# A change to a kernel

A Trainium2 kernel in raw Bass. Each change is traced through the code before it is run; then its result is given, and at the end why.

## The inputs

From the reference program:

~~~python
kernel_name = 'mk_adaln_d2_jaxref_r4_1f09a2'
~~~

The reference program's inputs, by name, type and shape:

~~~text
L0_attn_x: float32 [8, 512, 256]
L0_attn_W_ret: float32 [256, 256]
L0_attn_b_ret: float32 [256]
L0_attn_ln1_scale: float32 [256]
L0_attn_ln1_bias: float32 [256]
L0_attn_W1: float32 [256, 1024]
L0_attn_b1: float32 [1024]
L0_attn_W2: float32 [1024, 256]
L0_attn_b2: float32 [256]
L0_attn_ln2_scale: float32 [256]
L0_attn_ln2_bias: float32 [256]
L0_ffn_gate_w: float32 [256, 8]
L0_ffn_w1: float32 [8, 256, 128]
L0_ffn_b1: float32 [8, 128]
L0_ffn_w2: float32 [8, 128, 256]
L0_ffn_b2: float32 [8, 256]
L0_c: float32 [8, 256]
L0_wmod: float32 [256, 1536]
L1_attn_q_w: float32 [256, 256]
L1_attn_q_b: float32 [256]
L1_attn_k_w: float32 [256, 256]
L1_attn_k_b: float32 [256]
L1_attn_v_w: float32 [256, 256]
L1_attn_v_b: float32 [256]
L1_attn_o_w: float32 [256, 256]
L1_attn_o_b: float32 [256]
L1_attn_qn_scale: float32 [256]
L1_attn_kn_scale: float32 [256]
L1_ffn_sg_w: float32 [512, 256]
L1_ffn_su_w: float32 [512, 256]
L1_ffn_sd_w: float32 [256, 512]
L1_ffn_router_w: float32 [8, 256]
L1_ffn_routing_bias: float32 [8]
L1_ffn_wg: float32 [8, 512, 256]
L1_ffn_wu: float32 [8, 512, 256]
L1_ffn_wd: float32 [8, 256, 512]
L1_c: float32 [8, 256]
L1_wmod: float32 [256, 1536]
~~~

## The kernel

This version passes the check below. Parts that the changes do not touch are left out, as marked.

~~~python
from contextlib import ExitStack
import concourse.bass as bass
from concourse import mybir
F32 = mybir.dt.float32
F32R = mybir.dt.float32r
BF16 = mybir.dt.bfloat16
I32 = mybir.dt.int32
ALU = mybir.AluOpType
ACT = mybir.ActivationFunctionType
AX = mybir.AxisListType.X
P = 128
B, S, D = 8, 512, 256
NT = S // P
KC = D // P
F0 = 1024
MC = F0 // P
E = 8
# ... lines 18 to 20 left out
SA, CA, SB, CB = range(4)
# ... lines 22 to 37 left out
        last = pe.matmul(out, left(i), right(j), start=n == 0, stop=n == len(steps) - 1)
# ... lines 39 to 41 left out
class Core:
    def __init__(self, nc, ctx):
        self.nc, self.ctx, self.part_sems = nc, ctx, None
        self.x = self.sb("x", [P, B, NT, D])
        self.hT_store = self.sb("hT", [P, B, KC, S])
        self.hT = self.hT_store[:].rearrange("p b k s -> p k b s")
        self.logits = self.sb("logits", [P, B, NT, E])
# ... lines 49 to 51 left out
        self.mod = self.sb("mod", [P, 2, 4, KC, B])
# ... lines 53 to 66 left out
    def sem(self, name):
        sem = self.nc.alloc_semaphore(name)
# ... lines 69 to 79 left out
class Modulation:
    def __init__(self, c, layer, silu_c, w, rows, sign, ps):
        self.c, self.nc, self.layer = c, c.nc, layer
        n = f"mod{layer}_"
# ... lines 84 to 109 left out
    def keep_columns(self, dve):
        dve.wait_ge(self.mod_done, 1)
        m = self.ps[:, 0, 0:4 * KC * B].rearrange("p (i k b) -> p i k b", i=4, k=KC)
        for i in range(4):
            self.nc.vector.tensor_scalar(self.c.mod[:, self.layer, i], m[:, i], 1.0 if i in (CA, CB) else 0.0, None,
                                         ALU.add).then_inc(self.kept, 1)
    def keep_rows(self, dve):
        dve.wait_ge(self.gates_done, 1)
        g, sign, rows = self.ps[0:B, 1, :], self.sign, self.rows
        self.nc.vector.tensor_scalar(sign, g, 0.0, 2.0, ALU.is_ge, ALU.mult).then_inc(self.sign_done, 1)
        dve.wait_ge(self.sign_done, 1)
        self.nc.vector.tensor_scalar(sign, sign, -1.0, None, ALU.add).then_inc(self.sign_done, 1)
        dve.wait_ge(self.sign_done, 2)
        self.nc.vector.tensor_tensor(rows, g, sign, ALU.mult).then_inc(self.size_done, 1)
        dve.wait_ge(self.size_done, 1)
        self.nc.vector.scalar_tensor_tensor(out=rows, in0=rows, scalar=0.25, in1=sign, op0=ALU.max,
                                            op1=ALU.mult).then_inc(self.rows_done, 1)
# ... lines 127 to 182 left out
class Chooser:
    def __init__(self, c, ctx, name, batches):
# ... lines 185 to 195 left out
        self.logits, self.coef = (v[:, lo:hi].rearrange("p b t e -> p (b t) e") for v in (c.logits, c.coef))
# ... lines 197 to 201 left out
    def coefficients(self, dve):
# ... lines 203 to 205 left out
        nc.vector.tensor_reduce(self.peak[:], self.logits, AX, ALU.max)
        dve.drain()
        nc.vector.tensor_tensor(self.shifted[:], self.logits, self.spread(self.peak), ALU.subtract).then_inc(
# ... lines 209 to 222 left out
def retention_part(c, a, front):
    nc = c.nc
    with ExitStack() as ctx:
# ... lines 226 to 252 left out
        mod_rows, mod_sign = c.hT[0:B, 0, 7], c.hT[0:B, 1, 7]
# ... lines 254 to 273 left out
        next_done, nextT_done = c.sem("next_done"), c.sem("nextT_done")
        next_h_done, hT_kept = c.sem("next_h_done"), c.sem("hT_kept")
        logits_done, logits_kept, sums_read = c.sem("logits_done"), c.sem("logits_kept"), c.sem("sums_read")
# ... lines 277 to 284 left out
        with nc.Block() as block:
# ... lines 286 to 311 left out
            def _(pool):
# ... lines 313 to 327 left out
                def keep_hT(b):
                    pool.wait_ge(c.start, 1)
                    pool.wait_ge(next_h_done, b + 1)
                    nc.gpsimd.tensor_copy(c.hT[:, :, b, :], h_next[:]).then_inc(hT_kept, 1)
# ... lines 332 to 367 left out
            def _(pe):
# ... lines 369 to 417 left out
                def next_by_feature(b):
                    pe.wait_ge(next_done, b + 1)
                    transposes(nc.tensor, c, tp_ps, xn_x).then_inc(nextT_done, 1)
                def route(b):
                    pe.wait_ge(next_h_done, b + 1)
                    for t in range(NT):
                        for k in range(KC):
                            last = nc.tensor.matmul(tp_ps[:, 0, t * E:(t + 1) * E], h_next[:, k, t * P:(t + 1) * P],
                                                    gate_w[:, k, :], start=k == 0, stop=k == KC - 1)
                    last.then_inc(logits_done, 1)
                def iteration(b, first=False, final=False):
# ... lines 429 to 436 left out
                    if not first:
                        route(b - 1)
# ... lines 439 to 442 left out
                    if not final:
                        if not first:
                            pe.wait_ge(logits_kept, b)
# ... lines 446 to 469 left out
            def _(act):
                def modulate_x(b, to, *ks):
                    for k in ks:
                        act.wait_ge(c.start, 1)
                        nc.scalar.activation(to[:, k, :], tp_ps[:, k, :], ACT.Identity,
                                             bias=c.mod[:, 0, SA, k, bass.ds(b, 1)],
                                             scale=c.mod[:, 0, CA, k, bass.ds(b, 1)]).then_inc(h0_done, 1)
                def sigmoids(b):
                    for m in range(KC):
                        act.wait_ge(ret_done, KC * b + m + 1)
                        nc.scalar.activation(sig[:, m, :], ret_ps[:, m, :], ACT.Sigmoid,
                                             bias=b_ret[:, m:m + 1]).then_inc(sig_done, 1)
                def scale_h1(b):
                    act.wait_ge(n1T_done, b + 1)
                    for to in (h, h1_parts[:, HEAD]):
                        for k in range(KC):
                            last = nc.scalar.activation(to[:, k, :], tp_ps[:, k, :], ACT.Identity,
                                                        bias=ln1_bias[:, k:k + 1], scale=ln1_scale[:, k:k + 1])
                    last.then_inc(h1_done, 1)
                def gelu(b, ms):
                    for m in ms:
# ... lines 491 to 493 left out
                        nc.scalar.activation(g[:, m % G_BUFS, :], in_ps[:, m % 2, :], ACT.Gelu_apprx_tanh,
                                             bias=b_in[:, m:m + 1])
                        nc.scalar.activation(hidden[:, HEAD, m, :], in_ps[:, m % 2, :], ACT.Gelu_apprx_tanh,
                                             bias=b_in[:, m:m + 1]).then_inc(g_done, 1)
                def tail(b):
# ... lines 499 to 502 left out
                    for k in range(KC):
                        last = nc.scalar.activation(h_next[:, k, :], tp_ps[:, k, :], ACT.Identity,
                                                    bias=c.mod[:, 0, SB, k, bass.ds(b, 1)], scale=c.mod[:, 0, CB, k, bass.ds(b, 1)])
# ... lines 506 to 546 left out
            def _(dve):
# ... lines 548 to 613 left out
                def normalise_next(b, x_made):
                    dve.wait_ge(xT_done, x_made)
                    norm_next.apply(dve, b, xn_x, x_tile(b), next_done)
                def keep_logits(b):
                    dve.wait_ge(c.start, 1)
                    dve.wait_ge(logits_done, b + 1)
                    nc.vector.tensor_copy(c.logits[:, b], tp_ps[:, 0, 0:NT * E].rearrange("p (t e) -> p t e", t=NT)
                                          ).then_inc(logits_kept, 1)
                def iteration(b, first=False, final=False, x_left=True):
# ... lines 623 to 639 left out
                    if not first:
                        keep_logits(b - 1)
# ... lines 642 to 660 left out
                mods[0].keep_rows(dve)
# ... lines 662 to 676 left out
                mods[1].keep_rows(dve)
# ... lines 678 to 688 left out
def weight_splitter(c, ctx, name, weights):
# ... lines 690 to 694 left out
    def load(sp):
        for n, (view, split, scale) in enumerate(weights):
            if scale is not None:
                sp.dma_start(scales[n][:], scale).then_inc(loaded[n], 16)
            sp.dma_start(raw[n][:], view).then_inc(loaded[n], 16)
    def split(pool):
        n_scaled = 0
        for n, (view, to, scale) in enumerate(weights):
            pool.wait_ge(loaded[n], 16 if scale is None else 32)
            if scale is not None:
# ... lines 705 to 729 left out
def gelu_experts_part(c, front, load_next_weights, next_weights):
    nc = c.nc
    with ExitStack() as ctx:
# ... lines 733 to 752 left out
        (tables_set, head_done, h_split, coef_done, coefT_done, coefT_kept, bias_done, acc_set, up_done,
         g_done, hidden_split, down_done, acc_done, y_done, x_done, xn_done, xT_done, next_done, squares_done, kept, rms_done) = (
            c.sem("e0_" + n) for n in
            ("tables_set head_done h_split coef_done coefT_done coefT_kept bias_done acc_set up_done "
             "g_done hidden_split down_done acc_done y_done x_done xn_done xT_done next_done squares_done kept rms_done").split())
        with nc.Block() as block:
# ... lines 759 to 788 left out
            def _(pe):
# ... lines 790 to 826 left out
                def sum_squares(b):
                    pe.wait_ge(next_done, b + 1)
# ... lines 829 to 836 left out
                def route_last():
                    pe.wait_ge(last_h_done, KC)
                    for t in range(NT):
                        for k in range(KC):
                            last = nc.tensor.matmul(tp_ps[:, 0, t * E:(t + 1) * E], c.hT[:, k, B - 1, t * P:(t + 1) * P],
                                                    front.gate_w[:, k, :], start=k == 0, stop=k == KC - 1)
                    last.then_inc(last_logits_done, 1)
                def iteration(b, first=False, final=False):
                    for e in range(E):
# ... lines 846 to 849 left out
                        elif e == 4:
# ... lines 851 to 854 left out
                        elif e == 6:
# ... lines 856 to 873 left out
            def _(act):
                def head_of_h(b):
# ... lines 876 to 878 left out
                    nc.scalar.activation(h_parts[:, HEAD], c.hT[:, :, b, :], ACT.Identity).then_inc(head_done, 1)
                def keep_coefT(b):
# ... lines 881 to 883 left out
                    nc.scalar.activation(coefT[:], tp_ps[0:E, 0, :], ACT.Identity).then_inc(coefT_kept, 1)
                def gelu(b, e):
# ... lines 886 to 888 left out
                    nc.scalar.activation(g[:, e % 2, :], up_ps[:, e % 2, :], ACT.Gelu, bias=b_up[:, e:e + 1])
                    nc.scalar.activation(hidden[:, HEAD, e % 2, :], up_ps[:, e % 2, :], ACT.Gelu,
                                         bias=b_up[:, e:e + 1]).then_inc(g_done, 1)
                def set_acc(b, first):
# ... lines 893 to 895 left out
                    nc.scalar.activation(acc[:].rearrange("p t d -> p (t d)"), tp_ps[:].rearrange("p n s -> p (n s)"),
                                         ACT.Identity).then_inc(acc_set, 1)
                def modulate(b, k):
                    act.wait_ge(c.start, 1)
                    act.wait_ge(xT_done, b + 1)
                    shift, scale = c.mod[:, 1, SA, k, bass.ds(b, 1)], c.mod[:, 1, CA, k, bass.ds(b, 1)]
                    nc.scalar.activation(c.hT[:, k, b, :], tp_ps[:, k, :], ACT.Identity, bias=shift, scale=scale)
                    last = nc.scalar.activation(squares[:, k, :], tp_ps[:, k, :], ACT.Square, bias=shift, scale=scale)
                    if k == KC - 1:
                        last.then_inc(next_done, 1)
                def head_of_up(n):
                    lo, hi = (KC * e for e in CHUNKS[n])
                    nc.scalar.activation(w_up[:, HEAD, lo:hi], front.raw_up[:, lo:hi], ACT.Identity).then_inc(up_heads, 1)
                def head_of_down(n):
                    lo, hi = CHUNKS[n]
                    nc.scalar.activation(w_down[:, HEAD, lo:hi], front.raw_down[:, lo:hi], ACT.Identity).then_inc(down_heads, 1)
                def modulate_last(k):
                    act.wait_ge(last_turned, 1)
                    nc.scalar.activation(c.hT[:, k, B - 1, :], tp_ps[:, k, :], ACT.Identity,
                                         bias=c.mod[:, 0, SB, k, B - 1:B], scale=c.mod[:, 0, CB, k, B - 1:B]
                                         ).then_inc(last_h_done, 1)
                def iteration(b, first=False, final=False):
                    for e in range(E):
# ... lines 919 to 923 left out
                        elif first and e == 1:
                            head_of_up(2)
                        elif first and e == 2:
                            head_of_down(2)
                        elif first and e in (5, 6):
# ... lines 929 to 945 left out
            def _(dve):
                def rest_of_h(b):
                    dve.wait_ge(head_done, b + 1)
                    nc.vector.tensor_tensor(h_parts[:, REST], c.hT[:, :, b, :], h_parts[:, HEAD].bitcast(F32),
# ... lines 950 to 1001 left out
                def keep_last_logits():
                    dve.wait_ge(last_logits_done, 1)
                    nc.vector.tensor_copy(c.logits[:, B - 1], tp_ps[:, 0, 0:NT * E].rearrange("p (t e) -> p t e", t=NT)
                                          ).then_inc(last_logits_kept, 1)
                TAIL = {0: update_x, 1: moments, 2: normalise, 6: keep_sums}
                def iteration(b, first=False, final=False):
                    rest_hidden(b, 0)
                    for e in range(E):
# ... lines 1010 to 1013 left out
                        elif first and e == 1:
                            rest_of_up(2)
                        elif first and e == 2:
# ... lines 1017 to 1024 left out
                        elif first and e == 6:
# ... lines 1026 to 1039 left out
class Dispatch:
    def __init__(self, c, ctx):
# ... lines 1042 to 1053 left out
        self.earlier, self.every = cut(P, ("q",)), cut(P, ("q",))
# ... lines 1055 to 1062 left out
        (self.set, self.probs_done, self.weights_done, self.chosen_done, self.ranked, self.placed, self.rows_made,
         self.rows_kept, self.tagged, self.padded) = (
            c.sem("ds_" + v) for v in ("set probs_done weights_done chosen_done ranked placed rows_made "
                                       "rows_kept tagged padded").split())
# ... lines 1067 to 1083 left out
    def probabilities(self, act, b):
        if b:
            act.wait_ge(self.chosen_done, b)
        self.nc.scalar.activation(self.probs[:], self.c.logits[:, b], ACT.Sigmoid).then_inc(self.probs_done, 1)
    def choose(self, dve, b):
# ... lines 1089 to 1092 left out
        for t in range(NT):
# ... lines 1094 to 1096 left out
            if t == 1:
                nc.vector.tensor_tensor(self.c.logits[:, b], self.chosen[:],
# ... lines 1099 to 1103 left out
    def rank(self, pe, b, to):
        pe.wait_ge(self.chosen_done, b + 1)
        nc = self.nc
        nc.tensor.matmul(to, self.earlier[:], self.c.coef[:, b].rearrange("p t e -> p (t e)"), start=True, stop=False)
        nc.tensor.matmul(to, self.every[:], self.pm[:, NT * b:NT * (b + 1)].rearrange("p t e -> p (t e)"),
                         start=False, stop=True).then_inc(self.ranked, 1)
    def place_tokens(self, dve, b, at):
        nc, tiles = self.nc, slice(NT * b, NT * (b + 1))
        dve.wait_ge(self.ranked, b + 1)
        nc.vector.tensor_tensor(self.place[:], at.rearrange("p (t e) -> p t e", e=E), self.c.coef[:, b], ALU.mult)
        dve.drain()
        nc.vector.tensor_reduce(self.low[:], self.place[:], AX, ALU.min)
        nc.vector.tensor_reduce(self.total[:], self.place[:], AX, ALU.add)
        dve.drain()
        nc.vector.tensor_scalar(self.slots[:, 0, tiles], self.low[:], BIG, None, ALU.add)
        nc.vector.scalar_tensor_tensor(out=self.slots[:, 1, tiles], in0=self.total[:], scalar=BIG, in1=self.low[:],
                                       op0=ALU.add, op1=ALU.subtract).then_inc(self.placed, 1)
    def make_rows(self, pe, b, half, to):
        for t in (2 * half, 2 * half + 1):
            for k in range(KC):
                at = (t % 2 * KC + k) * P
                last = pe.transpose(to[:, at:at + P], self.c.hT[:, k, b, t * P:(t + 1) * P], self.c.ident[:])
        last.then_inc(self.rows_made, 1)
    def keep_rows(self, act, b, half, at):
        act.wait_ge(self.set, self.SET)
        if b >= 2:
            act.wait_ge(self.scattered[b % 2], self.PER_BATCH * (b // 2))
        act.wait_ge(self.rows_made, 2 * b + half + 1)
        self.nc.scalar.activation(self.rows[:, b % 2, 2 * half:2 * half + 2, 0:D], at.rearrange("p (t d) -> p t d", d=D),
                                  ACT.Copy).then_inc(self.rows_kept, 1)
    def tag(self, pool, b):
# ... lines 1135 to 1138 left out
        self.nc.gpsimd.tensor_copy(self.rows[:, b % 2, :, D:D + E], c.logits[:, b])
# ... lines 1140 to 1142 left out
        pool.wait_ge(self.rows_kept, 2 * (b + 1))
        pool.wait_ge(self.placed, b + 1)
    def scatter(self, pool, b, n):
        t, which = n // 2, n % 2
        at = NT * b + t
        pool.indirect_dma_start(self.c.slots_dram, bass.IndirectOffsetOnAxis(ap=self.slots[:, which, at:at + 1], axis=0),
                                self.rows[:, b % 2, t, :], None).then_inc(self.scattered[b % 2], 16)
# ... lines 1150 to 1165 left out
def attention_part(c, a, tables, ds, w_qk, w_v, w_o):
# ... lines 1167 to 1172 left out
    with ExitStack() as ctx:
# ... lines 1174 to 1195 left out
        a_ps = c.psum("at_a_ps", 2, ctx)
        sc_ps = c.psum("at_sc_ps", QUAD, ctx)
        o_ps = c.psum("at_o_ps", 2, ctx)
        tables_loaded = tables.loaded
        (tables_set, strips_set, head_done, h_split, qk_done, v_done, qk_scaled, v_kept,
         cos_done, rot_done, sin_done, qT_done, kT_done, q_head_done, k_head_done, qT_kept, kT_kept, v_placed, score_done, sig_done,
         av_done, raw_kept, turned_done, denom_done, inv_done, heads_done, oT_done, o_head_done, o_split, proj_done, gated,
         x_biased, x_done, xn_done, xT_done, next_done, logits_done, logits_kept, gb_done) = (
            c.sem("at_" + n) for n in
            ("tables_set strips_set head_done h_split qk_done v_done qk_scaled v_kept "
             "cos_done rot_done sin_done qT_done kT_done q_head_done k_head_done qT_kept kT_kept v_placed score_done sig_done "
             "av_done raw_kept turned_done denom_done inv_done heads_done oT_done o_head_done o_split proj_done gated "
             "x_biased x_done xn_done xT_done next_done logits_done logits_kept gb_done").split())
        N_TABLES = 16 * tables.LOADS
        def heads_of(v):
# ... lines 1211 to 1217 stand in the diff
            return a_ps[:, which, :]
        def pair_of(b, quad):
            return (2 * b + quad // 2) % 3
        def pairs(b):
            return {0: slice(0, 2), 1: slice(0, 3, 2), 2: slice(1, 3)}[b % 3]
        def stretches(b):
            if b % 3 == 1:
                return (slice(0, 2), slice(0, 2)), (slice(2, 4), slice(4, 6))
            first = b % 3
            return ((slice(0, 4), slice(first, first + 4)),)
        def in_bank(b, quad):
            return (quad + 2) % QUADS if b % 3 == 1 else quad
# ... lines 1230 to 1239 left out
        with nc.Block() as block:
# ... lines 1241 to 1256 left out
            def _(pool):
# ... lines 1258 to 1264 left out
                def times_cos(b, t):
                    if t >= 2 or not is_first(b):
                        pool.wait_ge(rot_done, NT * b + t - 1)
                    pool.wait_ge(qk_scaled, NT * b + t + 1)
                    nc.gpsimd.tensor_tensor(heads_of(rotated[:, t % 2, :]), heads_of(qk[:, t % 2, :]),
                                            cos[:, t, :].unsqueeze(1).broadcast_to([P, 2 * H, HD]),
                                            ALU.mult).then_inc(cos_done, 1)
                def place_values(b, par, early=False):
                    pool.wait_ge(v_kept, 2 * (b + 1))
                    if not early:
                        pool.wait_ge(av_done, UNITS * (b - 1))
                    pool.sem_inc(c.passed, 1)
                    nc.gpsimd.tensor_copy(
                        v_ones[:, par, :, 0:H * VW].rearrange("p t (h w) -> p t h w", w=VW)[:, :, :, 0:HD],
                        rows_by_token(b).rearrange("p t (h d) -> p t h d", d=HD)).then_inc(v_placed, 1)
                def scatter(b, n, unit=None):
                    if b >= 3:
                        if unit is not None:
                            pool.wait_ge(sig_done, UNITS * b + unit)
                        ds.scatter(pool, b - 3, n)
                def iteration(b, par, past, coming, early=False):
                    if coming:
# ... lines 1287 to 1304 stand in the diff
                    scatter(b, 5, 11)
                    if coming:
                        times_cos(b + 1, 3)
                    scatter(b, 6, 13)
                    scatter(b, 7, 15)
                pool.memset(eps[:], LN_EPS)
                pool.memset(ones[:], 1.0)
                pool.memset(v_ones[:], 1.0).then_inc(tables_set, 1)
                pool.wait_ge(tables_set, 1)
                norm_last.invert(pool, 0)
                pool.memset(sign[:], 1.0)
                pool.memset(odd[:], 1.0).then_inc(strips_set, 1)
# ... lines 1317 to 1324 left out
                for t in range(NT):
                    times_cos(0, t)
                pool.wait_ge(last_kept, 1)
                nc.gpsimd.tensor_tensor(c.inv_rms[:, B - 1], c.mean_square[:, B - 1], c.neg_half[:, 0:NT], ALU.pow
                                        ).then_inc(last_kept, 1)
                iteration(0, 0, False, True, early=True)
                ds.set_tables(pool)
                for b in range(1, B):
                    iteration(b, b % 2, True, b < B - 1)
                bias_x(B - 1)
            @block.tensor
            def _(pe):
                def values(b, *ts):
                    for t in ts:
# ... lines 1339 to 1349 stand in the diff
                    last.then_inc(v_done, 1)
# ... lines 1351 to 1358 stand in the diff
                            [(lambda i, k=k: h_parts[:, i, k, t * P:(t + 1) * P], lambda j, k=k: w_qk[:, j, k, :])
                             for k in range(KC)]).then_inc(qk_done, 1)
                def by_feature(b, t, which):
                    kept = (qT_kept, kT_kept)[which]
                    pe.wait_ge(rot_done, NT * b + t + 1)
                    if is_first(b):
                        if which and t >= 2:
                            pe.wait_ge(kept, t - 1)
                    elif t % 2:
                        pe.wait_ge(kept, NT * b + t)
                    elif which:
                        pe.wait_ge(qk_scaled, NT * b + t + 2)
# ... lines 1371 to 1397 left out
                    pe.wait_ge(sig_done, UNITS * b + u + 1)
                    for m in range(QUAD):
                        at = (QUAD * quad + m) * VW
                        last = nc.tensor.matmul(o_ps[MW * m:MW * (m + 1), quad % 2, :], v_ones[:, par, k, at:at + MW],
                                                wide[:, u % 2, m * S:(m + 1) * S], start=k == 0, stop=k == NT - 1)
                    last.then_inc(av_done, 1)
                def quad_by_token(b, quad):
                    pe.wait_ge(raw_kept, QUADS * b + quad + 1)
                    for t in range(NT):
                        last = nc.tensor.transpose(o_ps[:, quad % 2, t * P:(t + 1) * P],
                                                   o_raw[:, t * P:(t + 1) * P], c.ident[:])
# ... lines 1409 to 1414 stand in the diff
                def project(b, *ts):
                    for t in ts:
                        if t == 0:
                            pe.wait_ge(o_split, b + 1)
                        last = product(nc.tensor, rows_of(a_ps, t),
                                       [(lambda i, k=k: o_parts[:, i, k, t * P:(t + 1) * P],
                                         lambda j, k=k: w_o[:, j, k, :]) for k in range(KC)])
                    if t == NT - 1:
                        last.then_inc(proj_done, 1)
                def next_by_feature(b, coming):
                    if coming:
                        pe.wait_ge(qT_kept, NT * (b + 3))
# ... lines 1427 to 1437 stand in the diff
                    for u in range(UNITS):
                        if u + 1 < UNITS:
# ... lines 1440 to 1458 stand in the diff
                                project(b - 1, 0, 1)
                            elif u == 7:
# ... lines 1461 to 1482 stand in the diff
                                    pe.wait_ge(gated, b)
                                by_feature(b + 1, u - 8, 0)
                                by_feature(b + 1, u - 8, 1)
                            elif u in (10, 11):
                                queries_keys(b + 1, u - 8)
# ... lines 1488 to 1493 stand in the diff
                transposes(nc.tensor, c, o_ps, xn_last).then_inc(last_turned, 1)
                for t in range(NT):
                    queries_keys(0, t)
                by_feature(0, 0, 0)
                by_feature(0, 0, 1)
                by_feature(0, 1, 0)
                by_feature(0, 1, 1)
                pe.wait_ge(last_h_done, 1)
                pe.wait_ge(tables_set, 1)
                for t in range(NT):
                    for k in range(KC):
# ... lines 1505 to 1516 left out
                ds.make_rows(pe, B - 3, 1, sc_ps[:, 0, :])
                quad_by_token(B - 1, QUADS - 1)
                ds.make_rows(pe, B - 2, 0, sc_ps[:, 1, :])
                ds.make_rows(pe, B - 2, 1, sc_ps[:, 2, :])
                pe.wait_ge(logits_kept, B - 1)
                pe.wait_ge(ds.placed, B - 2)
                pe.wait_ge(ds.rows_kept, 2 * (B - 3) + 1)
# ... lines 1524 to 1526 left out
            def _(act):
                def head_of_h(b):
# ... lines 1529 to 1531 left out
                    nc.scalar.activation(h_parts[:, HEAD], c.hT[:, :, b, :], ACT.Copy).then_inc(head_done, 1)
                def sigmoids(b, u):
# ... lines 1534 to 1536 left out
                    nc.scalar.activation(wide[:, u % 2, :], sc_ps[:].rearrange("p n s -> p (n s)"),
                                         ACT.Sigmoid, scale=float(HD) ** -0.5).then_inc(sig_done, 1)
                def heads_by_feature(b, t):
                    cols = slice(t * P, (t + 1) * P)
                    act.wait_ge(qT_done, NT * b + t + 1)
                    nc.scalar.activation(in_pairs(qT[:, HEAD])[:, pairs(b), :, cols], by_pairs(strips_bank(b, t, 0)), ACT.Identity,
                                         scale=sign[:, 0:1]).then_inc(q_head_done, 1)
                    act.wait_ge(kT_done, NT * b + t + 1)
                    nc.scalar.activation(in_pairs(kT[:])[:, pairs(b), :, cols], by_pairs(strips_bank(b, t, 1)), ACT.Copy
                                         ).then_inc(k_head_done, 1)
                def output_head(b):
                    act.wait_ge(oT_done, b + 1)
                    nc.scalar.activation(o_parts[:, HEAD], a_ps[:], ACT.Copy).then_inc(o_head_done, 1)
                def modulate(b, ks=range(KC)):
# ... lines 1551 to 1561 stand in the diff
                        if past and u == 5:
                            output_head(b - 1)
                        if coming and u in (9, 10, 13, 14):
                            heads_by_feature(b + 1, {9: 0, 10: 1, 13: 2, 14: 3}[u])
                        if past and u == 15:
                            modulate(b - 1, range(1) if coming else range(KC))
                        if b >= 2 and u == 0:
# ... lines 1569 to 1577 stand in the diff
                    act.wait_ge(last_turned, 1)
                    for k in range(KC):
                        shift, scale = c.mod[:, 1, SA, k, B - 1:B], c.mod[:, 1, CA, k, B - 1:B]
                        nc.scalar.activation(c.hT[:, k, B - 1, :], o_ps[:, k, :], ACT.Identity, bias=shift, scale=scale)
                        last = nc.scalar.activation(last_squares[:, k, :], o_ps[:, k, :], ACT.Square, bias=shift, scale=scale)
                    last.then_inc(last_h_done, 1)
                head_of_h(0)
                nc.scalar.activation(spare[:], c.neg_half[:, 0:1], ACT.Sigmoid)
                modulate_last()
                act.wait_ge(strips_set, 2)
                for t in range(NT):
                    heads_by_feature(0, t)
# ... lines 1590 to 1592 left out
                ds.keep_rows(act, B - 3, 0, a_ps[:, 1, :])
                ds.keep_rows(act, B - 3, 1, sc_ps[:, 0, :])
                output_head(B - 1)
                act.wait_ge(logits_kept, B - 1)
                ds.probabilities(act, B - 2)
                ds.keep_rows(act, B - 2, 0, sc_ps[:, 1, :])
                ds.keep_rows(act, B - 2, 1, sc_ps[:, 2, :])
            @block.vector
            def _(dve):
                def rest_of_h(b):
                    dve.wait_ge(head_done, b + 1)
                    nc.vector.tensor_tensor(h_parts[:, REST], c.hT[:, :, b, :], h_parts[:, HEAD].bitcast(F32),
                                            ALU.subtract).then_inc(h_split, 1)
                def rotate(b, t):
# ... lines 1607 to 1609 left out
                    nc.vector.scalar_tensor_tensor(out=qk[:, buf, :], in0=bank(b, t),
                                                   scalar=c.inv_rms[:, b, t:t + 1], in1=qk_bias[:], op0=ALU.mult,
                                                   op1=ALU.add).then_inc(qk_scaled, 1)
                    dve.wait_ge(qk_scaled, NT * b + t + 1)
# ... lines 1614 to 1649 left out
                def keep_values(b, half):
                    dve.wait_ge(v_done, 2 * b + half + 1)
                    nc.vector.tensor_tensor(rows_by_token(b)[:, 2 * half:2 * half + 2, :], a_ps[:, half, :].rearrange("p (t d) -> p t d", t=2),
                                            v_bias[:].unsqueeze(1).broadcast_to([P, 2, D]), ALU.add).then_inc(v_kept, 1)
# ... lines 1654 to 1669 left out
                def output_rest(b):
                    dve.wait_ge(o_head_done, b + 1)
                    nc.vector.tensor_tensor(o_parts[:, REST], a_ps[:], o_parts[:, HEAD].bitcast(F32),
                                            ALU.subtract).then_inc(o_split, 1)
                def gate_rows(b):
                    dve.wait_ge(c.constants, 48)
                    dve.wait_ge(proj_done, b + 1)
                    nc.vector.tensor_tensor(rows_by_token(b), a_ps[:].rearrange("p n (t d) -> p (n t) d", d=D),
                                            c.gate[:, b, :].unsqueeze(1).broadcast_to([P, NT, D]),
                                            ALU.mult).then_inc(gated, 1)
                def update_x(b):
                    dve.wait_ge(c.start, 1)
                    dve.wait_ge(gated, b + 1)
                    dve.wait_ge(x_biased, b + 1)
                    nc.vector.tensor_tensor(c.x[:, b], c.x[:, b], rows_by_token(b), ALU.add).then_inc(x_done, 1)
                def moments(b):
                    dve.wait_ge(c.start, 1)
                    dve.wait_ge(x_done, b + 1)
                    norm.gather(lambda t: c.x[:, b, t, :])
# ... lines 1689 to 1712 stand in the diff
                        rotate(n, 1)
                    keep_quad(b, 0)
                    if coming:
                        add_turned(n, 0)
                    if past:
                        output_rest(p)
                    divide_quad(b, 0)
                    if coming:
                        add_turned(n, 1)
                    if past:
                        gate_rows(p)
                        update_x(p)
                    keep_quad(b, 1)
                    if coming:
# ... lines 1727 to 1729 left out
                    if coming:
                        keep_by_feature(n, 1)
                    divide_quad(b, 1)
                    if coming:
                        rotate(n, 2)
                        add_turned(n, 2)
                        rotate(n, 3)
                    keep_quad(b, 2)
                    if coming:
                        add_turned(n, 3)
                        keep_by_feature(n, 2)
                    if past:
                        normalise(p)
                    if coming:
                        keep_by_feature(n, 3)
                    if b >= 2:
                        ds.choose(dve, b - 2)
                    divide_quad(b, 2)
# ... lines 1748 to 1755 stand in the diff
                norm_last.apply(dve, 0, xn_last, lambda t: c.x[:, B - 1, t, :], last_rows_done)
                dve.wait_ge(tables_loaded, N_TABLES)
                keep_values(0, 0)
                keep_values(0, 1)
                rotate(0, 0)
                rotate(0, 1)
                add_turned(0, 0)
                add_turned(0, 1)
                rotate(0, 2)
                rotate(0, 3)
                dve.wait_ge(strips_set, 2)
                keep_by_feature(0, 0)
# ... lines 1768 to 1783 left out
def silu_experts_part(c, ds, a, out):
# ... lines 1785 to 1794 left out
    with ExitStack() as ctx:
# ... lines 1796 to 1830 left out
        (w_head_done, w_split, h_head_done, h_split, gate_done, up_done, silu_done, gu_done, hidden_head_done,
         hidden_split, down_done, down_read, shared_added, gated, summed, tables_set, counted, listed, turned,
         taken, y_done, added, x_done, stored, router_loaded, last_added, xn_done, xT_done, next_done, logits_done,
         logits_kept) = (
            c.sem("e1_" + n) for n in
            ("w_head_done w_split h_head_done h_split gate_done up_done silu_done gu_done hidden_head_done "
             "hidden_split down_done down_read shared_added gated summed tables_set counted listed turned "
             "taken y_done added x_done stored router_loaded last_added xn_done xT_done next_done logits_done "
             "logits_kept").split())
# ... lines 1840 to 1850 left out
        with nc.Block() as block:
# ... lines 1852 to 1917 left out
            def _(pool):
# ... lines 1919 to 1928 left out
                for k in range(LATE * 2 * NT):
# ... lines 1930 to 1934 left out
                    ds.scatter(pool, b, k % (2 * NT))
# ... lines 1936 to 1944 left out
            def _(pe):
                def last_by_feature():
                    pe.wait_ge(ds.placed, B - 1)
                    pe.wait_ge(xn_done, 1)
                    transposes(nc.tensor, c, tp_ps, last_rows).then_inc(xT_done, 1)
                def route_last():
                    pe.wait_ge(router_loaded, 32)
                    pe.wait_ge(next_done, 1)
                    for t in range(NT):
                        for k in range(KC):
                            last = nc.tensor.matmul(route_ps[:, t * E:(t + 1) * E], c.hT[:, k, B - 1, t * P:(t + 1) * P],
                                                    router_w[:, k, :], start=k == 0, stop=k == KC - 1)
                    last.then_inc(logits_done, 1)
                def beside_first(i):
                    if i == 1:
                        ds.rank(pe, B - 2, rank_ps)
                def beside_second(i):
                    if i == 1:
                        route_last()
                        ds.make_rows(pe, B - 1, 0, tp_ps[:, 1, :])
                    elif i == 3:
                        pe.wait_ge(ds.rows_kept, 2 * B - 1)
                        ds.make_rows(pe, B - 1, 1, tp_ps[:, 1, :])
                def count_tokens():
                    pe.wait_ge(ds.rows_kept, 2 * B)
                    ds.rank(pe, B - 1, rank_ps)
# ... lines 1971 to 2041 left out
                pe.wait_ge(ds.placed, B)
# ... lines 2043 to 2056 left out
            def _(act):
# ... lines 2058 to 2063 left out
                def head_of_h(b):
                    nc.scalar.activation(h_parts[:, HEAD], c.hT[:, :, b, :], ACT.Copy).then_inc(h_head_done, 1)
# ... lines 2066 to 2088 left out
                def modulate_last():
                    act.wait_ge(xT_done, 1)
                    for k in range(KC):
                        last = nc.scalar.activation(c.hT[:, k, B - 1, :], tp_ps[:, k, :], ACT.Identity,
                                                    bias=c.mod[:, 1, SB, k, B - 1:B], scale=c.mod[:, 1, CB, k, B - 1:B])
                    last.then_inc(next_done, 1)
                def beside_second(i):
                    if i == 1:
                        ds.keep_rows(act, B - 1, 0, tp_ps[:, 1, :])
                        act.wait_ge(logits_kept, 1)
                        ds.probabilities(act, B - 1)
                    elif i == 3:
                        ds.keep_rows(act, B - 1, 1, tp_ps[:, 1, :])
# ... lines 2102 to 2109 left out
                def scale_rows(j, buf, first=False):
# ... lines 2111 to 2114 left out
                    for t in range(TT):
                        last = nc.scalar.activation(y[:, buf, t, :], down_ps[:, buf, t * D:(t + 1) * D], ACT.Copy,
                                                    scale=row_coef[:, buf, t:t + 1])
# ... lines 2118 to 2161 left out
            def _(dve):
# ... lines 2163 to 2166 left out
                def rest_of_h(n, b):
                    dve.wait_ge(h_head_done, n + 1)
                    nc.vector.tensor_tensor(h_parts[:, REST], c.hT[:, :, b, :], h_parts[:, HEAD].bitcast(F32),
# ... lines 2170 to 2254 left out
                def sums_beside_first(i):
                    if i == 2:
                        gate_sums(0)
                    elif i == 3:
# ... lines 2259 to 2286 left out
                def beside_step_0(i):
# ... lines 2288 to 2291 left out
                    elif i == 1:
                        ds.place_tokens(dve, B - 2, rank_ps)
                    elif i == 2:
                        norm.apply(dve, 0, last_rows, lambda t: c.x[:, B - 1, t, :], xn_done)
                def beside_step_1(i):
                    if i == 1:
                        dve.wait_ge(logits_done, 1)
                        nc.vector.tensor_tensor(c.logits[:, B - 1], route_ps.rearrange("p (t e) -> p t e", t=NT),
                                                router_bias[:].unsqueeze(1).broadcast_to([P, NT, E]),
                                                ALU.add).then_inc(logits_kept, 1)
                    elif i == 2:
# ... lines 2303 to 2347 left out
                ds.place_tokens(dve, B - 1, rank_ps)
# ... lines 2349 to 2375 left out
        ds = Dispatch(c, ctx)
# ... lines 2377 to 2423 left out
        both = np.stack([gate.T, up.T]).reshape(2, KC, P, 2, 2 * P).transpose(2, 3, 1, 0, 4).reshape(P, -1)
# ... lines 2425 to 2446 left out
~~~

## The check

Each version is built for the chip and then run in the instruction-level simulator with its race detector on. The run must end, and the outputs must be finite and agree with the reference within bounds. A version can fail by a data race, a semaphore race, a deadlock, NaN or inf, wrong values, a read of memory that it has not written, or a refusal by the build. The simulator fills memory that was never written with NaN and refuses most reads of bytes that still belong to an earlier tile.

## Change 1, to the kernel above

~~~diff
--- before.py
+++ after.py
@@ -1211,7 +1211,8 @@
             return v.rearrange("p (h d) -> p h d", d=HD)
         def bank(b, t):
             return sc_ps[:, t - 2, :] if is_first(b) and t >= 2 else a_ps[:, t % 2, :]
-        ranks = a_ps[:, 0, 2 * NT * E:3 * NT * E]
+        def ranks(bank):
+            return a_ps[:, bank, 2 * NT * E:3 * NT * E]
         def strips_bank(b, t, which):
             if is_first(b):
                 return sc_ps[:, 2 + t % 2, :] if which else bank(b, t)
@@ -1287,18 +1288,17 @@
                         place_values(b + 1, 1 - par, early)
                     if coming:
                         times_cos(b + 1, 0)
+                        times_cos(b + 1, 1)
                     if b >= 3:
                         ds.tag(pool, b - 3)
                     scatter(b, 0)
-                    if coming:
-                        times_cos(b + 1, 1)
-                    scatter(b, 1, 5)
                     if past:
                         bias_x(b - 1)
+                    scatter(b, 1, 6)
                     scatter(b, 2, 7)
                     if past:
                         norm.invert(pool, b - 1)
-                    scatter(b, 3, 8)
+                    scatter(b, 3, 9)
                     scatter(b, 4, 10)
                     if coming:
                         times_cos(b + 1, 2)
@@ -1339,11 +1339,11 @@
                         if t == 0:
                             pe.wait_ge(h_split, b + 1)
                             if b >= 3:
-                                pe.wait_ge(logits_kept, b - 2)
-                            if b >= 4:
-                                pe.wait_ge(ds.placed, b - 3)
+                                pe.wait_ge(next_done, KC * (b - 3) + 1)
+                        if t == 2 and b >= 3:
+                            pe.wait_ge(logits_kept, b - 2)
                         if t == 2 and b >= 4:
-                            pe.wait_ge(ds.rows_kept, 2 * (b - 4) + 1)
+                            pe.wait_ge(ds.placed, b - 3)
                         last = product(nc.tensor, rows_of(a_ps, t),
                                        [(lambda i, k=k: h_parts[:, i, k, t * P:(t + 1) * P], lambda j, k=k: w_v[:, j, k, :])
                                         for k in range(KC)])
@@ -1351,8 +1351,6 @@
                 def queries_keys(b, t):
                     if t < 2:
                         pe.wait_ge(v_kept, 2 * b + t + 1)
-                    if t == 1 and b >= 4:
-                        pe.wait_ge(ds.rows_kept, 2 * (b - 3))
                     if t >= 2 and not is_first(b):
                         pe.wait_ge((qT_kept, kT_kept)[t - 2], NT * b + 2)
                     product(nc.tensor, bank(b, t),
@@ -1409,6 +1407,8 @@
                     last.then_inc(turned_done, 1)
                 def output_by_feature(b, coming):
                     pe.wait_ge(heads_done, QUADS * (b + 1))
+                    if b >= 2 and b < B - 1:
+                        pe.wait_ge(ds.rows_kept, 2 * (b - 1))
                     if coming:
                         pe.wait_ge(qk_scaled, NT * (b + 2) + 2)
                     transposes(nc.tensor, c, a_ps, rows_by_token(b)).then_inc(oT_done, 1)
@@ -1427,11 +1427,11 @@
                         pe.wait_ge(kT_kept, NT * (b + 3))
                     pe.wait_ge(xn_done, b + 1)
                     transposes(nc.tensor, c, a_ps, rows_by_token(b)).then_inc(xT_done, 1)
-                def route(b):
-                    pe.wait_ge(next_done, b + 1)
+                def route(b, bank):
+                    pe.wait_ge(next_done, KC * (b + 1))
                     for t in range(NT):
                         for k in range(KC):
-                            last = nc.tensor.matmul(a_ps[:, 0, t * E:(t + 1) * E], c.hT[:, k, b, t * P:(t + 1) * P],
+                            last = nc.tensor.matmul(a_ps[:, bank, t * E:(t + 1) * E], c.hT[:, k, b, t * P:(t + 1) * P],
                                                     router_w[:, k, :], start=k == 0, stop=k == KC - 1)
                     last.then_inc(logits_done, 1)
                 def iteration(b, par, past, coming):
@@ -1440,19 +1440,17 @@
                             scores(b, par, u + 1)
                         elif coming:
                             scores(b + 1, 1 - par, 0)
-                        if u == 0 and b >= 2:
-                            pe.wait_ge(next_done, b - 1)
-                            if b >= 3:
-                                ds.rank(pe, b - 3, ranks)
-                            route(b - 2)
-                            if b >= 3:
-                                ds.make_rows(pe, b - 3, 0, a_ps[:, 1, :])
                         attend(b, par, u)
                         if u % NT == 1 and u > NT:
                             quad_by_token(b, u // NT - 1)
                         if past:
                             if u == 1:
                                 quad_by_token(b - 1, QUADS - 1)
+                                if b >= 3:
+                                    pe.wait_ge(ds.rows_kept, 2 * (b - 3) + 1)
+                                    ds.rank(pe, b - 3, ranks(1))
+                                if b >= 2:
+                                    route(b - 2, 1)
                             elif u == 4:
                                 output_by_feature(b - 1, coming)
                             elif u == 6:
@@ -1461,22 +1459,17 @@
                                 project(b - 1, 2, 3)
                             elif u == 14:
                                 next_by_feature(b - 1, coming)
-                        if b >= 3 and u == 2:
-                            if coming:
-                                pe.wait_ge(v_kept, 2 * (b + 1) + 2)
-                            pe.wait_ge(ds.rows_kept, 2 * (b - 3) + 1)
-                            ds.make_rows(pe, b - 3, 1, a_ps[:, 1, :])
                         if not coming and u == 15:
-                            pe.wait_ge(next_done, b)
-                            ds.rank(pe, b - 2, ranks)
-                            route(b - 1)
+                            pe.wait_ge(next_done, KC * b)
+                            ds.rank(pe, b - 2, ranks(0))
+                            route(b - 1, 0)
                             ds.make_rows(pe, b - 2, 0, a_ps[:, 1, :])
                         if coming:
                             if u == 0:
                                 values(b + 1, 0, 1)
-                            elif u == 1:
+                            elif u == 2:
                                 values(b + 1, 2, 3)
-                            elif u in (2, 3):
+                            if u in (2, 3):
                                 queries_keys(b + 1, u - 2)
                             elif u in (8, 9):
                                 if past and u == 8:
@@ -1488,6 +1481,13 @@
                             elif u in (12, 13):
                                 by_feature(b + 1, u - 10, 0)
                                 by_feature(b + 1, u - 10, 1)
+                        if b >= 3 and u == 0:
+                            pe.wait_ge(next_done, KC * (b - 1))
+                            ds.make_rows(pe, b - 3, 0, a_ps[:, 1, :])
+                        if b >= 3 and u == 3:
+                            if coming:
+                                pe.wait_ge(qk_scaled, NT * (b + 1) + 1)
+                            ds.make_rows(pe, b - 3, 1, a_ps[:, 0, :])
                 values(0, 0, 1)
                 values(0, 2, 3)
                 pe.wait_ge(last_rows_done, 1)
@@ -1551,11 +1551,9 @@
                     act.wait_ge(c.start, 1)
                     act.wait_ge(xT_done, b + 1)
                     for k in ks:
-                        last = nc.scalar.activation(c.hT[:, k, b, :], a_ps[:, k, :], ACT.Identity,
-                                                    bias=c.mod[:, 1, SB, k, b:b + 1],
-                                                    scale=c.mod[:, 1, CB, k, b:b + 1])
-                    if KC - 1 in ks:
-                        last.then_inc(next_done, 1)
+                        nc.scalar.activation(c.hT[:, k, b, :], a_ps[:, k, :], ACT.Identity,
+                                             bias=c.mod[:, 1, SB, k, b:b + 1],
+                                             scale=c.mod[:, 1, CB, k, b:b + 1]).then_inc(next_done, 1)
                 def iteration(b, par, past, coming, h_after=True):
                     for u in range(UNITS):
                         sigmoids(b, u)
@@ -1569,9 +1567,11 @@
                             modulate(b - 2, range(1, KC))
                         if coming and h_after and u == 12:
                             head_of_h(b + 2)
-                        if b >= 3 and u in (1, 3):
-                            ds.keep_rows(act, b - 3, u // 2, a_ps[:, 1, :])
-                        if b >= 2 and u == 2:
+                        if b >= 3 and u == 1:
+                            ds.keep_rows(act, b - 3, 0, a_ps[:, 1, :])
+                        if b >= 3 and u == 4:
+                            ds.keep_rows(act, b - 3, 1, a_ps[:, 0, :])
+                        if b >= 2 and u == 3:
                             act.wait_ge(logits_kept, b - 1)
                             ds.probabilities(act, b - 2)
                 def modulate_last():
@@ -1689,24 +1689,24 @@
                     norm.aggregate(dve, b)
                 def normalise(b):
                     norm.apply(dve, b, rows_by_token(b), lambda t: c.x[:, b, t, :], xn_done)
-                def keep_logits(b):
+                def keep_logits(b, bank):
                     dve.wait_ge(c.start, 1)
                     dve.wait_ge(logits_done, b + 1)
-                    nc.vector.tensor_tensor(c.logits[:, b], a_ps[:, 0, 0:NT * E].rearrange("p (t e) -> p t e", t=NT),
+                    nc.vector.tensor_tensor(c.logits[:, b], a_ps[:, bank, 0:NT * E].rearrange("p (t e) -> p t e", t=NT),
                                             router_bias[:].unsqueeze(1).broadcast_to([P, NT, E]),
                                             ALU.add).then_inc(logits_kept, 1)
                 def iteration(b, par, past, coming, h_after=True):
                     n, p = b + 1, b - 1
                     if past:
                         keep_quad(p, QUADS - 1)
-                    if b >= 2:
-                        keep_logits(b - 2)
-                    if b >= 3:
-                        ds.place_tokens(dve, b - 3, ranks)
                     if coming:
                         keep_values(n, 0)
                     if past:
                         divide_quad(p, QUADS - 1)
+                    if b >= 3:
+                        ds.place_tokens(dve, b - 3, ranks(1))
+                    if b >= 2:
+                        keep_logits(b - 2, 1)
                     if coming:
                         keep_values(n, 1)
                         rotate(n, 0)
@@ -1748,8 +1748,8 @@
                     if coming and h_after:
                         rest_of_h(b + 2)
                     if not coming:
-                        keep_logits(p)
-                        ds.place_tokens(dve, b - 2, ranks)
+                        keep_logits(p, 0)
+                        ds.place_tokens(dve, b - 2, ranks(0))
                 norm_last.gather(lambda t: c.x[:, B - 1, t, :])
                 norm_last.aggregate(dve, 0)
                 rest_of_h(0)
~~~

### Trace

1. Hunks in order.
 - `ranks` becomes a function of the a_ps bank, columns 64..95.
 - Pool: `times_cos(b + 1, 1)` and `bias_x` move earlier, and two scatter units change.
 - `values`: waits now on `next_done` KC*(b-3)+1, and at t == 2 on `logits_kept` and `ds.placed`. The `rows_kept` waits go.
 - `queries_keys`: loses its `rows_kept` wait.
 - `output_by_feature`: gains `rows_kept` 2*(b-1).
 - `route` takes a bank and waits KC*(b+1).
 - PE iteration: rank and route move to u == 1 in bank 1, `make_rows` half 0 to the end of u == 0 (bank 1), half 1 to u == 3 (bank 0), and values 2,3 to u == 2.
 - ACT: `modulate` increments `next_done` per k. `keep_rows` sits at u 1 and 4, `probabilities` at u 3.
 - DVE: `keep_logits` takes a bank. Within an iteration `place_tokens` now stands before `keep_logits`, both after `divide_quad(p, QUADS - 1)`.

2. `next_done` counts. `modulate(q)` gives 2q+1 after k=0 and 2q+2 after k=1. In iteration b=3, `values(4, 0, 1)` waits for 3, which is `modulate(1)` k=0. Its increment comes in ACT iteration 2 at u 15. Bank 0 is then free, while k=1 still reads bank 1 at u 0 of iteration 3. Values 0,1 write only bank 0. The printed waits agree with this: u == 0 asks 4 at b=3 and 12 at b=7, and the last u == 15 asks 14, which is `modulate(6)` whole. Counts close.

3. Is bank 1 free for `make_rows(b-3, 0)` at u == 0? Its wait of KC*(b-1) covers `modulate(b-2)` k=1, the last reader. ACT `keep_rows(b - 3, 0, ...)` at u 1 waits `rows_made` 2(b-3)+1 and raises `rows_kept` to the same value. PE at u 1 waits for exactly 2*(b-3)+1 before `ds.rank`. That covers the removed wait in `values` t == 2 as well, since rank and values stand on the same PE queue in this order.

4. Bank 0 for half 1. At b=3, u == 3, the wait is `qk_scaled` NT*4+1 = 17, made by `rotate(4, 0)` after reading `bank(4, 0)`, a_ps bank 0. ACT reads the rows at u 4, making `rows_kept` 2. The next writer is `output_by_feature(2, ...)` at u 4, which waits `rows_kept` 2*(2-1) = 2. At b=7 its argument is 6 and it waits 10, while `keep_rows(4, 1)` makes 2*4+2 = 10. Without `coming`, bank 0 holds only k=0 of batch 5, released by `next_done` 12. This site closes.

5. Could the new order deadlock? PE u 1 needs ACT `keep_rows` at u 1, which follows `sigmoids(b, 1)`. Its scores were issued at PE u 0. PE u 2 needs `logits_kept` b-1 and `placed` b-2. DVE reaches them after `keep_values(n, 0)` (v_done from u 0) and `divide_quad` (turned at u 1). PE u 3 needs `rotate(n, 0)`, whose product is issued at u 2. ACT u 4 needs the u 3 transposes, and scores for unit 4 are issued before them. Pool `times_cos(b+1, 1)` needs `rotate(n, 1)`, which precedes any `add_turned(n, ...)` on DVE. No cycle among printed lines. The waits inside `bias_x` are left out.

6. Does moving `keep_values(n, 0)` ahead of `keep_logits` lose an ordering on the token rows? `v_done` comes from a PE product issued after the batch b-2 transposes, and `values` also waits `next_done`, which follows `xT_done`. The Trainium skill's TensorE page says matmuls complete in program order. Closed.

7. The rank and route pair in bank 1. PE at u 1 issues
 `ds.rank(pe, b - 3, ranks(1))`, ending `.then_inc(self.ranked, 1)`, then
 `route(b - 2, 1)`, which writes `a_ps[:, bank, t * E:(t + 1) * E]`, columns 0..31 of bank 1.
 The only wait between them is `pe.wait_ge(next_done, KC * (b + 1))` for b-2, that is KC*(b-1). At b=3 this is 4, already met at the end of u 0. Eight matmuls to bank 1 therefore follow the rank immediately.

8. Who reads the ranks? DVE now runs
 `ds.place_tokens(dve, b - 3, ranks(1))` before `keep_logits(b - 2, 1)`.
 `place_tokens` waits only `self.ranked` b-2, then reads `at`, columns 64..95 of bank 1 on all 128 partitions, in a `tensor_tensor`. Does something earlier on DVE imply that route is over? `keep_values(n, 0)` waits on the u 0 product, and `divide_quad(p, 3)` concerns `quad_by_token`, issued before the rank. Neither covers route. Does route wait for the read? `ds.placed` is waited on only in `values` t == 2 at u 2, after route. So neither direction is ordered.

9. The old text differs at this point: DVE ran `keep_logits(b - 2)` first, whose `logits_done` wait follows the route, and only then read the ranks. The swap removes that cover. The columns are disjoint, so no value is overwritten. However, the Trainium skill's PSUM page states that a TensorE write and a VectorE read in one bank and quadrant collide even at different addresses, and must be guarded per bank. Both accesses span all quadrants of bank 1.

10. First trip: b=3, with rank(0) and route(1, 1) while DVE does `place_tokens(0)`. At b=2 there is no rank, so route stands alone and `keep_logits(0, 1)` waits it out. A middle trip, b=5, repeats the hazard, and b=7 does also. The final pair at u == 15 uses bank 0 with `keep_logits(p, 0)` ahead of `place_tokens`, so there the read comes after `logits_done`. `make_rows` after it goes to bank 1, a different bank.

11. Start flags: in bank 1, rank's two-step group is finished before route's first start clears bits, and every route group is complete in turn. The values remain right in arithmetic.

12. Weighing: counts, buffers and queue order close elsewhere. The riskiest new access is the DVE read of `ranks(1)` beside route's writes to the same bank, and no line closes it. It is first met in iteration 3. The forecast is a PSUM bank conflict reported as a data race.

Verdict before the run: it fails with a data race (chance of passing: 17 in 100).

### Result

The version failed with a data race.

~~~text
PsumBankConflict: PSUM bank conflict (core 0): DVE READ(at_a_ps) and the earlier PE WRITE(at_a_ps) both use PSUM bank 1, partitions 0-31, and nothing orders them: the earlier instruction is PE instruction #4202 and engine DVE is only synchronized with PE instructions through #4194.
Prior Instruction I-5210 :  PE Matmult out=[dt.float32@at_a_ps_set+536:[[1024, 128], [1, 8]]] in=[dt.float32@at_router_w_set+8:[[16, 128], [1, 8]], dt.float32@hT_set+1920:[[8192, 128], [1, 128]]] start_tensor_calc=False stop_tensor_calc=True tile_size=(128, 128) tile_position=(0, 0)  update:S[at_logits_done]++1
Current Instruction I-8363 : DVE TensorTensor wait:S[ds_ranked]>=1 out=[dt.float32@shared_set+3496:[[3584, 128], [1, 32]]] in=[dt.float32@at_a_ps_set+576:[[1024, 128], [1, 32]], dt.float32@coef_set:[[256, 128], [1, 32]]] op=AluOpType.mult 
~~~

## Trying a fix

Steps 7 to 9 already found this. PE #4202, writing columns 24..31 at +536, is the last matmul of `route`. The DVE read at +576 is `place_tokens`, whose `ds_ranked` wait reaches only #4194. DVE must also wait for `logits_done` before that read.

~~~diff
--- before.py
+++ after.py
@@ -1705,4 +1705,5 @@
                         divide_quad(p, QUADS - 1)
                     if b >= 3:
+                        dve.wait_ge(logits_done, b - 1)
                         ds.place_tokens(dve, b - 3, ranks(1))
                     if b >= 2:
~~~

`route(b - 2, 1)` raises `logits_done` to b-1, so both bank 1 reads follow it. `keep_logits` needs that count next anyway, so no new cycle appears. Keeping `place_tokens` first matters at b=7: there `output_by_feature` reaches `placed` only through `logits_kept`, the ACT wait at u 3 and `rows_kept` 10. A plain swap would lose that. The remaining risk is a fault in left-out lines, such as a stale `next_done` count, which this first fault hid. Chance of passing: 83 in 100.

The patched version passed the check.

The pass confirms that the added wait closes the reported pair and that no deadlock or later fault hid behind it in the simulator; the patched version was not run on a chip. It cures the fault, giving up only the overlap of the ranks read with route. The forecast's "only through" is too narrow: the `pe.wait_ge(sig_done, UNITS * b + u + 1)` of unit 4, likely in `attend`, also follows the ACT wait at u 3.

## Why change 1 failed

The rule comes from the message and the Trainium skill's PSUM page: two engines may not use one bank and quadrant together, even at different columns. That page reports error 1004 and wrong read data when the two accesses overlap in time, so a run on the chip could fail in the same way. Before the change, `keep_logits` ran first and its wait covered the route.

The trace in hindsight. The forecast of the trace was right. Steps 7 and 8 decided it: eight route matmuls follow the increment that `place_tokens` waits for.

Step 8 has one false clause: "`ds.placed` is waited on only in `values` t == 2 at u 2". PE also has `pe.wait_ge(ds.placed, B - 2)` after the loop, and Pool waits for it before its scatters. None of these orders the failing pair.

The trace did not follow what protects DVE's bank 1 reads in iteration 7, where `values` does not run. There `keep_logits` comes after `place_tokens`, so ACT's `logits_kept` wait at u 3, passed on to PE by `rows_kept`, covers both reads. The patched version keeps that order.

Step 5 left the waits inside `bias_x` open. The patched version leaves those lines alone and passed, so they cause no deadlock in the simulator.

To carry over. When reads of two results in one PSUM bank are reordered, check each read against every write that another engine makes to the same bank and quadrant. Either the read waits for the write or the write waits for the read, at disjoint columns too. The writer's next reuse must wait for whichever read is now last, including in the iteration where a guarded call is skipped.
